# Waits that guard reuse of the two shared PSUM banks in the T and bias-row products of the pipelined attention-convolution kernel

A Trainium2 kernel in raw Bass, reviewed for correctness before it was run.

## The reference

~~~python
import numpy as np
import jax
import jax.numpy as jnp
def _softmax(x, axis=-1):
    return jax.nn.softmax(x, axis=axis)
def _gelu(x):
    return jax.nn.gelu(x, approximate=True)
def _silu(x):
    return jax.nn.silu(x)
def _sigmoid(x):
    return jax.nn.sigmoid(x)
def _layernorm(x, axis=-1, eps=1e-05):
    m = jnp.mean(x, axis=axis, keepdims=True)
    v = jnp.var(x, axis=axis, keepdims=True)
    return (x - m) / jnp.sqrt(v + eps)
def _scatter_add(tgt, idx, src, axis=0):
    return tgt.at[idx].add(src)
def _segment_sum(src, seg, n):
    return jax.ops.segment_sum(src, seg, n)
kernel_name = 'mk_conv_preact_d1_conv_nhwc16_r2_6c1e6b'
def setup_inputs(seed: int=0):
    np.random.seed(seed)
    _w = jnp.asarray
    def _rec_inputs():
        import jax
        import jax.numpy as jnp
        _gk = jax.random.key(seed)
        x = -0.0002928 + 1 * jax.random.normal(jax.random.fold_in(_gk, 1), (8, 256, 32, 16), jnp.float32)
        return x
    x = _rec_inputs()
    def _L0_conv_setup():
        import jax, jax.numpy as jnp
        import numpy as np
        B, S, C_IN, M = (8, 256, 32, 16)
        C_OUT, N_HEADS = (32, 8)
        C_H = C_OUT * N_HEADS
        def _mv_linear(x, W, b):
            return jnp.einsum('oc,bscm->bsom', W, x) + b[None, None, :, None]
        key = jax.random.key(seed)
        ks = jax.random.split(key, 9)
        scale = 0.02
        return {'x': jax.random.normal(ks[0], (B, S, C_IN, M), dtype=jnp.float32), 'Wq': jax.random.normal(ks[1], (C_H, C_IN), dtype=jnp.float32) * scale, 'bq': jnp.zeros((C_H,), dtype=jnp.float32), 'Wk': jax.random.normal(ks[2], (C_H, C_IN), dtype=jnp.float32) * scale, 'bk': jnp.zeros((C_H,), dtype=jnp.float32), 'Wv': jax.random.normal(ks[3], (C_H, C_IN), dtype=jnp.float32) * scale, 'bv': jnp.zeros((C_H,), dtype=jnp.float32), 'Wo': jax.random.normal(ks[4], (C_OUT, C_H), dtype=jnp.float32) * scale, 'bo': jnp.zeros((C_OUT,), dtype=jnp.float32)}
    _L0_conv_all = _L0_conv_setup()
    _L0_conv_in = {k: v for k, v in _L0_conv_all.items() if k in ('Wq', 'bq', 'Wk', 'bk', 'Wv', 'bv', 'Wo', 'bo')}
    del _L0_conv_all
    return {'x': x, 'L0_conv_Wq': _L0_conv_in['Wq'], 'L0_conv_bq': _L0_conv_in['bq'], 'L0_conv_Wk': _L0_conv_in['Wk'], 'L0_conv_bk': _L0_conv_in['bk'], 'L0_conv_Wv': _L0_conv_in['Wv'], 'L0_conv_bv': _L0_conv_in['bv'], 'L0_conv_Wo': _L0_conv_in['Wo'], 'L0_conv_bo': _L0_conv_in['bo']}
def reference(x, L0_conv_Wq, L0_conv_bq, L0_conv_Wk, L0_conv_bk, L0_conv_Wv, L0_conv_bv, L0_conv_Wo, L0_conv_bo):
    import jax
    import jax.numpy as jnp
    def _L0_conv_ref(x, Wq, bq, Wk, bk, Wv, bv, Wo, bo):
        import jax, jax.numpy as jnp
        import numpy as np
        B, S, C_IN, M = (8, 256, 32, 16)
        C_OUT, N_HEADS = (32, 8)
        C_H = C_OUT * N_HEADS
        def _mv_linear(x, W, b):
            return jnp.einsum('oc,bscm->bsom', W, x) + b[None, None, :, None]
        Q = _mv_linear(x, Wq, bq)
        K = _mv_linear(x, Wk, bk)
        V = _mv_linear(x, Wv, bv)
        Vp = jnp.transpose(V, (0, 3, 1, 2))
        Kt = jnp.transpose(K, (0, 3, 1, 2))
        Qp = jnp.transpose(Q, (0, 3, 2, 1))
        QK = Qp @ Kt
        A = jax.nn.softmax(QK, axis=-1)
        out = jnp.einsum('bmcC,bmsC->bsCm', A, Vp)
        return _mv_linear(out, Wo, bo)
    def _gn(v, G=8, eps=1e-05):
        B_, H_, W_, C_ = v.shape
        g = v.reshape(B_, H_, W_, G, C_ // G)
        m = jnp.mean(g, axis=(1, 2, 4), keepdims=True)
        s = jnp.var(g, axis=(1, 2, 4), keepdims=True)
        return ((g - m) / jnp.sqrt(s + eps)).reshape(v.shape)
    def _ln_c(v, eps=1e-06):
        m = jnp.mean(v, axis=-1, keepdims=True)
        s = jnp.var(v, axis=-1, keepdims=True)
        return (v - m) / jnp.sqrt(s + eps)
    def _ln_t(v, eps=1e-05):
        m = jnp.mean(v, axis=-1, keepdims=True)
        s = jnp.var(v, axis=-1, keepdims=True)
        return (v - m) / jnp.sqrt(s + eps)
    def _to_tokens(v):
        B_, H_, W_, C_ = v.shape
        return v.reshape(B_, H_ * W_, C_)
    def _from_tokens(t, like):
        return t.reshape(like.shape)
    x = x + _L0_conv_ref(_gn(x), L0_conv_Wq, L0_conv_bq, L0_conv_Wk, L0_conv_bk, L0_conv_Wv, L0_conv_bv, L0_conv_Wo, L0_conv_bo)
    return x
_drawn_inputs = setup_inputs
def setup_inputs(seed=0):
    import zlib
    import numpy as np
    out = dict(_drawn_inputs(seed))
    spreads = {'L0_conv_bq': (0.0, 0.388),
     'L0_conv_bk': (0.0, 0.338),
     'L0_conv_bv': (0.0, 0.1),
     'L0_conv_bo': (0.0, 0.1)}
    factors = {'L0_conv_Wq': 8.0, 'L0_conv_Wk': 3.111}
    for name, (base, spread) in spreads.items():
        noise = np.random.default_rng([zlib.crc32(name.encode()), seed]).standard_normal(out[name].shape)
        drawn = base * np.exp(spread * noise) if base else spread * noise
        out[name] = jnp.asarray(drawn.astype(out[name].dtype))
    for name, factor in factors.items():
        out[name] = (out[name] * factor).astype(out[name].dtype)
    return out
~~~

## The kernel before

This version deadlocked:

~~~text
DeadlockException: Deadlock detected!
simulate(): machine quiescent with 13 timeline(s) still parked — deadlock:
  core 0 I-133: parked on SemWait { wait: SyncWait { sync_type: semaphore, id: 128, ant_name: Some("parts_done"), wait_mode: sem_ge_reg, wait_value: None, wait_reg: Some("SP_tmp_130") }, receive_overhead_ns: 0 }
  core 0 I-1509: parked on SemWait { wait: SyncWait { sync_type: semaphore, id: 122, ant_name: Some("t23_mm"), wait_mode: sem_ge_reg, wait_value: None, wait_reg: Some("DVE_tmp_1492") }, receive_overhead_ns: 11 }
  core 0 I-1930: parked on SemWait { wait: SyncWait { sync_type: semaphore, id: 131, ant_name: Some("maxed"), wait_mode: sem_ge_reg, wait_value: None, wait_reg: Some("Activation_tmp_1927") }, receive_overhead_ns: 4 }
  core 0 I-2254: parked on SemWait { wait: SyncWait { sync_type: semaphore, id: 125, ant_name: Some("t23_done"), wait_mode: sem_ge_reg, wait_value: None, wait_reg: Some("Pool_tmp_2250") }, receive_overhead_ns: 8 }
  core 0 I-678: parked on DeviceAcquire { device: Engine { engine: PE, component: WAIT_STAGE }, role: OTHER, parts: DeviceParts { mask: 65535, mode: 0 } }
  core 0 I-678: parked on SemWait { wait: SyncWait { sync_type: semaphore, id: 145, ant_name: Some("yb_done"), wait_mode: sem_ge_reg, wait_value: None, wait_reg: Some("PE_tmp_675") }, receive_overhead_ns: 29 }
  core 0 I-679: parked on DeviceAcquire { device: Engine { engine: PE, component: WAIT_STAGE }, role: OTHER, parts: DeviceParts { mask: 65535, mode: 0 } }
[cut]
~~~

~~~python
import numpy as np
from contextlib import ExitStack
import concourse.bass as bass
from concourse import mybir
B, S, C, M = 8, 256, 32, 16
CH = 256
G = 8
P = 128
Q = P // C
T = M // Q
SC = S // P
HC = CH // P
PER_GROUP = S * C * (M // G)
EPS = 1e-5
LO = C
ST = 3 * C + 3
DIAG = 0
SAME = DIAG + C
MEAN = SAME + P
PICK = MEAN + 2 * P
ONES = PICK + M
LOMASK = ONES + C
OWN = LOMASK + 1
NCONST = OWN + Q
def shape_constants():
    p = np.arange(P)
    k = np.zeros((P, NCONST), np.float32)
    k[p, DIAG + p % C] = 1.0
    k[:, SAME:SAME + P] = (p[:, None] // (2 * C) == p[None, :] // (2 * C)) / PER_GROUP
    for hf in range(2):
        rows = (p // C) % 2 == hf
        k[rows, MEAN + hf * P:MEAN + (hf + 1) * P] = -1.0 / (PER_GROUP * C)
    for m in range(M):
        k[C * (m % Q) + m // Q, PICK + m] = 1.0
    k[:, ONES:ONES + C] = 1.0
    k[2 * C:3 * C, LOMASK] = -1.0
    k[3 * C + 2, LOMASK] = -1.0
    k[p, OWN + p // C] = 1.0
    return k
def build(nc, x_rows, x_cols, wq_stack, wk_rep, bk_rep, wv, wo, bv, bo_rep, consts, y_cols):
    f32 = mybir.dt.float32
    f32r = mybir.dt.float32r
    ALU = mybir.AluOpType
    ACT = mybir.ActivationFunctionType
    AX = mybir.AxisListType
    NS = 4
    AHEAD = 2
    RLAG = 2
    CLAG = 3
    NSTACK = 3 * Q + 3
    ctx = ExitStack()
    with ctx:
        def sb(name, shape, dt=f32):
            return ctx.enter_context(nc.sbuf_tensor(name, shape, dt))
        def bank(name):
            return ctx.enter_context(nc.psum_tensor(name, [P, 512], f32))
        def sem(name):
            return ctx.enter_context(nc.semaphore(name))
        k_sb = sb("k_sb", [P, NCONST])
        wq_raw = sb("wq_raw", [ST, CH])
        wq_hi = sb("wq_hi", [ST, CH], f32r)
        wq_st = sb("wq_st", [ST, CH], f32r)
        wk_sb = sb("wk_sb", [P, CH])
        bk_sb = sb("bk_sb", [P, CH])
        bk_all = sb("bk_all", [M, CH])
        wv_sb = sb("wv_sb", [P, HC, C])
        wo_sb = sb("wo_sb", [P, HC, C])
        wobv = sb("wobv", [P, HC, Q, C])
        bv_sb = sb("bv_sb", [P, HC])
        bo_sb = sb("bo_sb", [P, 1])
        half = sb("half", [P, T])
        xs = sb("xs", [P, SC, M, C])
        xT = sb("xT", [P, B, T, S])
        xc = sb("xc", [P, SC, M, C + 1])
        xcT = sb("xcT", [P, T, S])
        part = sb("part", [P, G // 2])
        nm = sb("nm", [P, G])
        nmT = sb("nmT", [P, B, T])
        gram = sb("gram", [P, T, C + 1])
        gdiag = sb("gdiag", [P, T, C])
        trace = sb("trace", [P, T])
        vare = sb("vare", [P, T])
        rs2 = sb("rs2", [P, T])
        rs = sb("rs", [P, B, T])
        rs_now = sb("rs_now", [P, T])
        gnorm = sb("gnorm", [P, T, C])
        ssum = sb("ssum", [P, T])
        gblk = sb("gblk", [P, T, Q, C])
        sblk = sb("sblk", [P, T, Q])
        t_sb = sb("t_sb", [P, T, CH])
        t_hi = sb("t_hi", [P, T, CH], f32r)
        t_lo = sb("t_lo", [P, T, CH], f32r)
        tb_sb = sb("tb_sb", [M, CH])
        tb_hi = sb("tb_hi", [M, CH], f32r)
        tb_lo = sb("tb_lo", [M, CH], f32r)
        stack = sb("stack", [ST, 2, M, CH], f32r)
        negmax = sb("negmax", [P, NS, HC])
        rowsum = sb("rowsum", [P, NS, HC])
        e_sb = sb("e_sb", [P, NS, HC, CH])
        recip = sb("recip", [P, T, Q, HC, C])
        a_sb = sb("a_sb", [P, CH])
        aT = sb("aT", [P, HC, M])
        ws = sb("ws", [P, HC, T, Q, C])
        wf = sb("wf", [P, T, C])
        wblk = sb("wblk", [P, T, Q, C])
        beff = sb("beff", [P, T])
        yb = sb("yb", [P, T, S])
        yo = sb("yo", [P, T, S])
        s_bank = [bank(f"s_bank{i}") for i in range(NS)]
        acc = bank("acc")
        bx = bank("bx")
        by = bank("by")
        bz = bank("bz")
        k_loaded = sem("k_loaded")
        w_loaded = sem("w_loaded")
        xs_loaded = sem("xs_loaded")
        xT_loaded = sem("xT_loaded")
        set_pool = sem("set_pool")
        set_dve = sem("set_dve")
        part_mm = sem("part_mm")
        part_done = sem("part_done")
        mean_mm = sem("mean_mm")
        mean_done = sem("mean_done")
        centred = sem("centred")
        gram_mm = sem("gram_mm")
        gram_done = sem("gram_done")
        diag_done = sem("diag_done")
        trace_done = sem("trace_done")
        var_mm = sem("var_mm")
        vare_done = sem("vare_done")
        var_done = sem("var_done")
        rs_done = sem("rs_done")
        pool_step = sem("pool_step")
        gblk_done = sem("gblk_done")
        t01_mm = sem("t01_mm")
        t23_mm = sem("t23_mm")
        tb_mm = sem("tb_mm")
        t01_done = sem("t01_done")
        t23_done = sem("t23_done")
        tb_done = sem("tb_done")
        hi_done = sem("hi_done")
        parts_done = sem("parts_done")
        stacked = sem("stacked")
        scores = sem("scores")
        maxed = sem("maxed")
        exped = sem("exped")
        inverted = sem("inverted")
        summed = sem("summed")
        acc_read = sem("acc_read")
        a_mm = sem("a_mm")
        a_done = sem("a_done")
        ws_done = sem("ws_done")
        xcT_done = sem("xcT_done")
        w_mm = sem("w_mm")
        wf_done = sem("wf_done")
        wblk_done = sem("wblk_done")
        y01_mm = sem("y01_mm")
        y23_mm = sem("y23_mm")
        yb_done = sem("yb_done")
        yo_done = sem("yo_done")
        y_stored = sem("y_stored")
        def after(eng, s, count):
            if not (isinstance(count, int) and count <= 0):
                eng.wait_ge(s, count)
        def settled(eng):
            eng.nop(nofuse=True)
        diag_m = k_sb[:, DIAG:DIAG + C]
        same_m = k_sb[:, SAME:SAME + P]
        pick_m = k_sb[:, PICK:PICK + M]
        own_m = k_sb[:, OWN:OWN + Q]
        ones_m = k_sb[:, ONES:ONES + C]
        block = ctx.enter_context(nc.Block())
        @block.sync
        def _(sp):
            def load_rows(j):
                after(sp, centred, j)
                settled(sp)
                after(sp, part_mm, j)
                settled(sp)
                sp.dma_start(xs[:, :, :, :], x_rows[bass.ds(j, 1)].rearrange("b (h p) m c -> p (b h) m c", p=P)
                             ).then_inc(xs_loaded, 16)
            def load_cols(j):
                sp.dma_start(xT[:, bass.ds(j, 1), :, :], x_cols[bass.ds(j, 1)].rearrange("b t p s -> p b t s")
                             ).then_inc(xT_loaded, 16)
            def stack_up(j, side):
                after(sp, scores, M * (j - 1))
                settled(sp)
                sp.wait_ge(parts_done, j + 1)
                settled(sp)
                for row, part_of in ((0, t_hi), (C, t_lo), (2 * C, t_hi)):
                    for q in range(Q):
                        dst = stack[row:row + C, side, q:M:Q, :]
                        sp.dma_start(dst.bitcast(f32), part_of[C * q:C * q + C, :, :].bitcast(f32)).then_inc(stacked, 16)
                for row, part_of in ((3 * C, tb_hi), (3 * C + 1, tb_lo), (3 * C + 2, tb_hi)):
                    dst = stack[row:row + 1, side, :, :]
                    sp.dma_start(dst.bitcast(f32), part_of[:, :].bitcast(f32)).then_inc(stacked, 16)
            def store(j):
                sp.wait_ge(yo_done, j + 1)
                settled(sp)
                sp.dma_start(y_cols[bass.ds(j, 1)].rearrange("b t p s -> p b t s"), yo[:, None, :, :]
                             ).then_inc(y_stored, 16)
            sp.dma_start(k_sb[:, :], consts).then_inc(k_loaded, 16)
            load_rows(0)
            for dst, src in ((wk_sb, wk_rep), (bk_sb, bk_rep), (wq_raw, wq_stack),
                             (bv_sb, bv), (bo_sb, bo_rep)):
                sp.dma_start(dst[:, :], src).then_inc(w_loaded, 16)
            for dst, src in ((wv_sb, wv), (wo_sb, wo)):
                sp.dma_start(dst[:, :, :], src.rearrange("(h p) c -> p h c", p=P)).then_inc(w_loaded, 16)
            load_rows(1)
            stack_up(0, 0)
            def element(b, side, stat, nxt, out):
                load_cols(b)
                if nxt:
                    stack_up(b + 1, side)
                if stat:
                    load_rows(b + 2)
                if out:
                    store(b - 1)
            element(0, 1, True, True, False)
            with sp.Fori(1, B - 2) as b:
                element(b, (b + 1) % 2, True, True, True)
            element(B - 2, (B - 1) % 2, False, True, True)
            element(B - 1, 0, False, False, True)
            store(B - 1)
            sp.wait_ge(y_stored, 16 * B)
        @block.tensor
        def _(pe):
            def sum_rows(j):
                pe.wait_ge(xs_loaded, 16 * (j + 1))
                after(pe, t01_done, j)
                for ch in range(SC):
                    for hf in range(2):
                        k = 2 * ch + hf
                        mm = nc.tensor.matmul(bx[C * k:C * k + C, 0:CH], ones_m,
                                              xs[:, ch, 8 * hf:8 * hf + 8, :].rearrange("p m c -> p (m c)"),
                                              start=True, stop=True)
                mm.then_inc(part_mm, 1)
            def mean(j):
                pe.wait_ge(part_done, j + 1)
                for hf in range(2):
                    mm = nc.tensor.matmul(bx[:, 4 * hf:4 * hf + 4], k_sb[:, MEAN + P * hf:MEAN + P * hf + P],
                                          part[:, :], start=True, stop=True)
                mm.then_inc(mean_mm, 1)
            def gram_of(j):
                pe.wait_ge(mean_done, j + 1)
                pe.wait_ge(centred, j + 1)
                for t in range(T):
                    for ch in range(SC):
                        for q in range(Q):
                            mm = nc.tensor.matmul(bx[C * q:C * q + C, (C + 1) * t:(C + 1) * (t + 1)],
                                                  xc[:, ch, Q * t + q, 0:C], xc[:, ch, Q * t + q, :],
                                                  start=(ch == 0), stop=(ch == SC - 1))
                mm.then_inc(gram_mm, 1)
            def variance(j):
                pe.wait_ge(gram_done, j + 1)
                pe.wait_ge(trace_done, j + 1)
                nc.tensor.matmul(bx[:, 0:T], same_m, trace[:, :], start=True, stop=True).then_inc(var_mm, 1)
            def t_product(j, first, dst, done):
                pe.wait_ge(gblk_done, j + 1)
                if first == 0:
                    pe.wait_ge(vare_done, j + 1)
                else:
                    after(pe, yb_done, T * (j - 1))
                for i in range(2):
                    mm = nc.tensor.matmul(dst[:, CH * i:CH * i + CH],
                                          gblk[:, first + i].rearrange("p q c -> p (q c)"), wk_sb[:, :],
                                          start=True, stop=True)
                mm.then_inc(done, 1)
            def tb_product(j):
                pe.wait_ge(gblk_done, j + 1)
                after(pe, yb_done, T * (j - 1))
                nc.tensor.matmul(by[0:M, 0:CH], sblk[:, :, :].rearrange("p t q -> p (t q)"), wk_sb[:, :],
                                 start=True, stop=True).then_inc(tb_mm, 1)
            def score(b, p, side):
                pe.wait_ge(stacked, 16 * NSTACK * (b + 1))
                n = M * b + p
                after(pe, exped, n - NS + 1)
                settled(pe)
                for h in range(HC):
                    mm = nc.tensor.matmul(s_bank[p % NS][:, CH * h:CH * h + CH], wq_st[:, P * h:P * h + P],
                                          stack[:, side, p, :], start=True, stop=True)
                mm.then_inc(scores, 1)
            def column_sums(b, p):
                t, q = p // Q, p % Q
                pe.wait_ge(inverted, M * b + p + 1)
                if p == 0:
                    after(pe, acc_read, b)
                for h in range(HC):
                    mm = nc.tensor.matmul(acc[C * q:C * q + C, 0:CH], recip[:, t, q, h, :],
                                          e_sb[:, p % NS, h, :],
                                          start=(t == 0 and h == 0), stop=(t == T - 1 and h == HC - 1))
                mm.then_inc(summed, 1)
            def a_columns(j):
                pe.wait_ge(acc_read, j + 1)
                after(pe, tb_done, min(j + 2, B) if isinstance(j, int) else j + 2)
                for h in range(HC):
                    mm = nc.tensor.matmul(by[:, M * h:M * h + M], a_sb[:, P * h:P * h + P], pick_m,
                                          start=True, stop=True)
                mm.then_inc(a_mm, 1)
            def weights(j):
                pe.wait_ge(a_done, j + 1)
                pe.wait_ge(ws_done, j + 1)
                for h in range(HC):
                    for q in range(Q):
                        nc.tensor.matmul(by[C * q:C * q + C, 0:T * C], wv_sb[:, h, :], ws[:, h, :, q, :],
                                         start=(h == 0), stop=(h == HC - 1))
                for h in range(HC):
                    mm = nc.tensor.matmul(by[:, P:P + M], wobv[:, h].rearrange("p q c -> p (q c)"), aT[:, h, :],
                                          start=(h == 0), stop=(h == HC - 1))
                mm.then_inc(w_mm, 1)
            def y_product(j, first, dst, done):
                pe.wait_ge(wblk_done, j + 1)
                pe.wait_ge(wf_done, j + 1)
                pe.wait_ge(xcT_done, j + 1)
                if first:
                    after(pe, t23_done, min(j + 2, B) if isinstance(j, int) else j + 2)
                for i in range(2):
                    mm = nc.tensor.matmul(dst[:, S * i:S * i + S],
                                          wblk[:, first + i].rearrange("p q c -> p (q c)"), xcT[:, first + i, :],
                                          start=True, stop=True)
                mm.then_inc(done, 1)
            def element(b, side, stat, nxt, out, last=False):
                for p in range(M):
                    if p + AHEAD < M:
                        score(b, p + AHEAD, side)
                    elif nxt:
                        score(b + 1, p + AHEAD - M, 1 - side)
                    if p >= CLAG:
                        column_sums(b, p - CLAG)
                    elif out:
                        column_sums(b - 1, p - CLAG + M)
                    if nxt and p == 2:
                        t_product(b + 1, 0, bx, t01_mm)
                    if nxt and p == 3:
                        t_product(b + 1, 2, bz, t23_mm)
                    if nxt and p == 4:
                        tb_product(b + 1)
                    if stat and p == 5:
                        sum_rows(b + 2)
                    if out and p == 6:
                        a_columns(b - 1)
                    if stat and p == 7:
                        mean(b + 2)
                    if out and p == 9:
                        weights(b - 1)
                    if stat and p == 10:
                        gram_of(b + 2)
                    if out and p == 12:
                        y_product(b - 1, 0, by, y01_mm)
                    if out and p == 13:
                        y_product(b - 1, 2, bz, y23_mm)
                    if stat and p == 13:
                        variance(b + 2)
            def statistics(j):
                sum_rows(j)
                mean(j)
                gram_of(j)
                variance(j)
            pe.wait_ge(k_loaded, 16)
            pe.wait_ge(set_pool, 1)
            statistics(0)
            pe.wait_ge(w_loaded, 16 * 7)
            pe.wait_ge(set_dve, 2)
            t_product(0, 0, bx, t01_mm)
            t_product(0, 2, bz, t23_mm)
            tb_product(0)
            statistics(1)
            for p in range(AHEAD):
                score(0, p, 0)
            element(0, 0, True, True, False)
            with pe.Fori(1, B - 2) as b:
                element(b, b % 2, True, True, True)
            element(B - 2, (B - 2) % 2, False, True, True)
            element(B - 1, (B - 1) % 2, False, False, True)
            for p in range(M - CLAG, M):
                column_sums(B - 1, p)
            a_columns(B - 1)
            weights(B - 1)
            y_product(B - 1, 0, by, y01_mm)
            y_product(B - 1, 2, bz, y23_mm)
        @block.vector
        def _(dve):
            def sum_groups(j):
                dve.wait_ge(part_mm, j + 1)
                nc.vector.tensor_reduce(part[:, :], bx[:, 0:CH].rearrange("p (g e) -> p g e", g=G // 2),
                                        op=ALU.add, axis=AX.X).then_inc(part_done, 1)
            def read_mean(j):
                dve.wait_ge(mean_mm, j + 1)
                after(dve, centred, j)
                nc.vector.tensor_copy(nm[:, :], bx[:, 0:G])
                means = bx[:, 0:G].rearrange("p (t k) -> p t k", k=2)
                for k in range(2):
                    rows = slice(2 * C * k, 2 * C * (k + 1))
                    last = nc.vector.tensor_copy(nmT[rows, bass.ds(j, 1), :], means[rows, None, :, k])
                last.then_inc(mean_done, 1)
            def read_gram(j):
                dve.wait_ge(gram_mm, j + 1)
                after(dve, gblk_done, j)
                nc.vector.tensor_copy(gram[:, :, :].rearrange("p t c -> p (t c)"),
                                      bx[:, 0:T * (C + 1)]).then_inc(gram_done, 1)
                dve.wait_ge(diag_done, j + 1)
                nc.vector.tensor_reduce(trace[:, :], gdiag[:, :, :], op=ALU.add, axis=AX.X).then_inc(trace_done, 1)
            def read_variance(j):
                dve.wait_ge(var_mm, j + 1)
                nc.vector.tensor_scalar(vare[:, :], bx[:, 0:T], EPS, None, ALU.add).then_inc(vare_done, 1)
                dve.wait_ge(vare_done, j + 1)
                nc.vector.reciprocal(rs2[:, :], vare[:, :]).then_inc(var_done, 1)
            def read_t(j, first, src, ready, done):
                dve.wait_ge(ready, j + 1)
                dve.wait_ge(gblk_done, j + 1)
                after(dve, parts_done, j)
                for i in range(2):
                    last = nc.vector.scalar_tensor_tensor(t_sb[:, first + i, :], bk_sb[:, :],
                                                          ssum[:, first + i:first + i + 1],
                                                          src[:, CH * i:CH * i + CH], ALU.mult, ALU.add)
                last.then_inc(done, 1)
            def read_tb(j):
                dve.wait_ge(tb_mm, j + 1)
                after(dve, parts_done, j)
                nc.vector.tensor_tensor(tb_sb[:, :], by[0:M, 0:CH], bk_all[:, :], ALU.add).then_inc(tb_done, 1)
            def maximum(b, p):
                dve.wait_ge(scores, M * b + p + 1)
                nc.vector.tensor_reduce(negmax[:, p % NS, :],
                                        s_bank[p % NS][:, :].rearrange("p (h n) -> p h n", h=HC),
                                        op=ALU.max, axis=AX.X, negate=True).then_inc(maxed, 1)
            def invert(b, p):
                t, q = p // Q, p % Q
                dve.wait_ge(exped, M * b + p + 1)
                nc.vector.reciprocal(recip[:, t, q, :, t], rowsum[:, p % NS, :]).then_inc(inverted, 1)
            def read_acc(j):
                dve.wait_ge(summed, M * (j + 1))
                after(dve, a_mm, j)
                nc.vector.tensor_copy(a_sb[:, :], acc[:, 0:CH]).then_inc(acc_read, 1)
            def read_a(j):
                dve.wait_ge(a_mm, j + 1)
                after(dve, w_mm, j)
                nc.vector.tensor_copy(aT[:, :, :].rearrange("p h m -> p (h m)"),
                                      by[:, 0:HC * M]).then_inc(a_done, 1)
            def read_weights(j):
                dve.wait_ge(w_mm, j + 1)
                dve.wait_ge(rs_done, j + 1)
                after(dve, wblk_done, j)
                after(dve, yb_done, T * j)
                nc.vector.tensor_tensor(wf[:, :, :], by[:, 0:T * C].rearrange("p (t c) -> p t c", t=T),
                                        rs[:, bass.ds(j, 1), :].rearrange("p b t -> p (b t)")[:, :, None]
                                        .to_broadcast([P, T, C]), ALU.mult)
                for q in range(Q):
                    rows = slice(C * q, C * q + C)
                    bias = by[rows, P:P + M].rearrange("p (t q) -> p t q", q=Q)[:, :, q]
                    last = nc.vector.tensor_scalar(beff[rows, :], bias, bo_sb[rows, :], None, ALU.add)
                last.then_inc(wf_done, 1)
            def element(b, stat, nxt, out):
                for p in range(M):
                    maximum(b, p)
                    if p >= RLAG:
                        invert(b, p - RLAG)
                    elif out:
                        invert(b - 1, p - RLAG + M)
                    if out and p == 3:
                        read_acc(b - 1)
                    if nxt and p == 3:
                        read_t(b + 1, 0, bx, t01_mm, t01_done)
                    if nxt and p == 4:
                        read_t(b + 1, 2, bz, t23_mm, t23_done)
                    if nxt and p == 5:
                        read_tb(b + 1)
                    if stat and p == 6:
                        sum_groups(b + 2)
                    if out and p == 7:
                        read_a(b - 1)
                    if stat and p == 8:
                        read_mean(b + 2)
                    if out and p == 10:
                        read_weights(b - 1)
                    if stat and p == 11:
                        read_gram(b + 2)
                    if stat and p == 14:
                        read_variance(b + 2)
            def statistics(j):
                sum_groups(j)
                read_mean(j)
                read_gram(j)
                read_variance(j)
            dve.wait_ge(w_loaded, 16 * 7)
            dve.wait_ge(k_loaded, 16)
            nc.vector.tensor_copy(wq_hi[:, :], wq_raw[:, :]).then_inc(set_dve, 1)
            dve.wait_ge(set_dve, 1)
            nc.vector.scalar_tensor_tensor(wq_st[:, :], wq_hi[:, :].bitcast(f32), k_sb[0:ST, LOMASK:LOMASK + 1],
                                           wq_raw[:, :], ALU.mult, ALU.add).then_inc(set_dve, 1)
            dve.wait_ge(set_pool, 1)
            statistics(0)
            read_t(0, 0, bx, t01_mm, t01_done)
            read_t(0, 2, bz, t23_mm, t23_done)
            read_tb(0)
            statistics(1)
            element(0, True, True, False)
            with dve.Fori(1, B - 2) as b:
                element(b, True, True, True)
            element(B - 2, False, True, True)
            element(B - 1, False, False, True)
            for p in range(M - RLAG, M):
                invert(B - 1, p)
            read_acc(B - 1)
            read_a(B - 1)
            read_weights(B - 1)
        @block.scalar
        def _(act):
            def exponentials(b, p):
                n = M * b + p
                act.wait_ge(maxed, n + 1)
                after(act, summed, n - NS + 1)
                for h in range(HC):
                    last = nc.scalar.activation(e_sb[:, p % NS, h, :], s_bank[p % NS][:, CH * h:CH * h + CH],
                                                ACT.Exp, bias=negmax[:, p % NS, h:h + 1],
                                                accum_out=rowsum[:, p % NS, h:h + 1])
                last.then_inc(exped, 1)
            def read_y(j, first, src, ready):
                act.wait_ge(ready, j + 1)
                after(act, yo_done, j)
                for i in range(2):
                    nc.scalar.activation(yb[:, first + i, :], src[:, S * i:S * i + S], ACT.Identity,
                                         bias=beff[:, first + i:first + i + 1]).then_inc(yb_done, 1)
            def element(b, out):
                for p in range(M):
                    exponentials(b, p)
                    if out and p == 13:
                        read_y(b - 1, 0, by, y01_mm)
                    if out and p == 14:
                        read_y(b - 1, 2, bz, y23_mm)
            nc.scalar.preload_act_table(ACT.Exp)
            element(0, False)
            with act.Fori(1, B - 2) as b:
                element(b, True)
            element(B - 2, True)
            element(B - 1, True)
            read_y(B - 1, 0, by, y01_mm)
            read_y(B - 1, 2, bz, y23_mm)
        @block.gpsimd
        def _(pool):
            def centre_rows(j):
                pool.wait_ge(mean_done, j + 1)
                pool.wait_ge(xs_loaded, 16 * (j + 1))
                after(pool, gram_mm, j)
                for ch in range(SC):
                    shift = nm[:, :, None, None].to_broadcast([P, G, M // G, C])
                    last = nc.gpsimd.tensor_tensor(
                        xc[:, ch, :, 0:C].rearrange("p (g k) c -> p g k c", g=G),
                        xs[:, ch, :, :].rearrange("p (g k) c -> p g k c", g=G), shift, ALU.add)
                last.then_inc(centred, 1)
            def diagonal(j):
                pool.wait_ge(gram_done, j + 1)
                after(pool, trace_done, j)
                nc.gpsimd.tensor_tensor(gdiag[:, :, :], gram[:, :, 0:C],
                                        diag_m[:, None, :].to_broadcast([P, T, C]), ALU.mult
                                        ).then_inc(diag_done, 1)
            def blocks(j):
                pool.wait_ge(var_done, j + 1)
                nc.gpsimd.tensor_tensor(rs_now[:, :], vare[:, :], half[:, :], ALU.pow).then_inc(pool_step, 1)
                nc.gpsimd.tensor_tensor(gnorm[:, :, :], gram[:, :, 0:C],
                                        rs2[:, :, None].to_broadcast([P, T, C]), ALU.mult).then_inc(pool_step, 1)
                pool.wait_ge(pool_step, 3 * j + 2)
                after(pool, t01_mm, j)
                after(pool, t23_mm, j)
                after(pool, tb_mm, j)
                after(pool, t23_done, j)
                settled(pool)
                nc.gpsimd.tensor_tensor(ssum[:, :], gram[:, :, C], rs_now[:, :], ALU.mult).then_inc(pool_step, 1)
                nc.gpsimd.tensor_copy(rs[:, bass.ds(j, 1), :], rs_now[:, None, :]).then_inc(rs_done, 1)
                nc.gpsimd.tensor_tensor(gblk[:, :, :, :], gnorm[:, :, None, :].to_broadcast([P, T, Q, C]),
                                        own_m[:, None, :, None].to_broadcast([P, T, Q, C]), ALU.mult)
                pool.wait_ge(pool_step, 3 * j + 3)
                nc.gpsimd.tensor_tensor(sblk[:, :, :], ssum[:, :, None].to_broadcast([P, T, Q]),
                                        own_m[:, None, :].to_broadcast([P, T, Q]), ALU.mult).then_inc(gblk_done, 1)
            def parts(j):
                pool.wait_ge(t01_done, j + 1)
                pool.wait_ge(t23_done, j + 1)
                pool.wait_ge(tb_done, j + 1)
                after(pool, stacked, 16 * NSTACK * j)
                settled(pool)
                nc.gpsimd.tensor_copy(t_hi[:, :, :], t_sb[:, :, :])
                nc.gpsimd.tensor_copy(tb_hi[:, :], tb_sb[:, :]).then_inc(hi_done, 1)
                pool.wait_ge(hi_done, j + 1)
                nc.gpsimd.tensor_tensor(t_lo[:, :, :], t_sb[:, :, :], t_hi[:, :, :].bitcast(f32), ALU.subtract)
                nc.gpsimd.tensor_tensor(tb_lo[:, :], tb_sb[:, :], tb_hi[:, :].bitcast(f32), ALU.subtract
                                        ).then_inc(parts_done, 1)
            def centre_cols(j):
                pool.wait_ge(xT_loaded, 16 * (j + 1))
                pool.wait_ge(mean_done, j + 1)
                after(pool, y23_mm, j)
                settled(pool)
                shift = nmT[:, bass.ds(j, 1), :].rearrange("p b t -> p (b t)")[:, :, None].to_broadcast([P, T, S])
                nc.gpsimd.tensor_tensor(xcT[:, :, :], xT[:, bass.ds(j, 1), :, :].rearrange("p b t s -> p (b t) s"),
                                        shift, ALU.add).then_inc(xcT_done, 1)
            def scale_wo(j):
                pool.wait_ge(a_done, j + 1)
                after(pool, w_mm, j)
                nc.gpsimd.tensor_tensor(ws[:, :, :, :, :].rearrange("p h t q c -> p h (t q) c"),
                                        wo_sb[:, :, None, :].to_broadcast([P, HC, M, C]),
                                        aT[:, :, :, None].to_broadcast([P, HC, M, C]), ALU.mult
                                        ).then_inc(ws_done, 1)
            def weight_blocks(j):
                pool.wait_ge(wf_done, j + 1)
                after(pool, y23_mm, j)
                settled(pool)
                nc.gpsimd.tensor_tensor(wblk[:, :, :, :], wf[:, :, None, :].to_broadcast([P, T, Q, C]),
                                        own_m[:, None, :, None].to_broadcast([P, T, Q, C]), ALU.mult
                                        ).then_inc(wblk_done, 1)
            def residual(j):
                pool.wait_ge(yb_done, T * (j + 1))
                after(pool, y_stored, 16 * j)
                settled(pool)
                nc.gpsimd.tensor_tensor(yo[:, :, :], yb[:, :, :],
                                        xT[:, bass.ds(j, 1), :, :].rearrange("p b t s -> p (b t) s"), ALU.add
                                        ).then_inc(yo_done, 1)
            nc.gpsimd.memset(recip[:, :, :, :, :], 0.0)
            nc.gpsimd.memset(half[:, :], -0.5)
            nc.gpsimd.memset(xc[:, :, :, C:C + 1], 1.0)
            pool.wait_ge(w_loaded, 16 * 7)
            nc.gpsimd.tensor_scalar(bk_all[:, :], bk_sb[0:M, :], float(S), 0.0, ALU.mult, ALU.add)
            for h in range(HC):
                last = nc.gpsimd.tensor_scalar(wobv[:, h], wo_sb[:, h, None, :].to_broadcast([P, Q, C]),
                                               bv_sb[:, h:h + 1], 0.0, ALU.mult, ALU.add)
            last.then_inc(set_pool, 1)
            centre_rows(0)
            diagonal(0)
            blocks(0)
            parts(0)
            centre_rows(1)
            diagonal(1)
            blocks(1)
            def element(b, stat, nxt, out):
                if nxt:
                    parts(b + 1)
                if out:
                    centre_cols(b - 1)
                    scale_wo(b - 1)
                if stat:
                    centre_rows(b + 2)
                if out:
                    weight_blocks(b - 1)
                if stat:
                    diagonal(b + 2)
                    blocks(b + 2)
                if out:
                    residual(b - 1)
            element(0, True, True, False)
            with pool.Fori(1, B - 2) as b:
                element(b, True, True, True)
            element(B - 2, False, True, True)
            element(B - 1, False, False, True)
            centre_cols(B - 1)
            scale_wo(B - 1)
            weight_blocks(B - 1)
            residual(B - 1)
def kernel(x, L0_conv_Wq, L0_conv_bq, L0_conv_Wk, L0_conv_bk, L0_conv_Wv, L0_conv_bv, L0_conv_Wo, L0_conv_bo):
    import concourse.bacc as bacc
    from concourse.bass_utils import run_bass_kernel_spmd
    x, wq, bq, wk, bk, wv, bv, wo, bo = (np.asarray(a) for a in (
        x, L0_conv_Wq, L0_conv_bq, L0_conv_Wk, L0_conv_bk, L0_conv_Wv, L0_conv_bv, L0_conv_Wo, L0_conv_bo))
    arrays = {
        "x_rows": x.transpose(0, 1, 3, 2),
        "x_cols": x.transpose(0, 3, 2, 1).reshape(B, T, P, S),
        "wq_stack": np.concatenate([wq.T] * 3 + [bq[None]] * 3),
        "wk_rep": np.concatenate([wk.T] * Q),
        "bk_rep": np.broadcast_to(bk, (P, CH)),
        "wv": wv,
        "wo": wo.T,
        "bv": bv.reshape(HC, P).T,
        "bo_rep": np.tile(bo, Q)[:, None],
        "consts": shape_constants(),
    }
    arrays = {name: np.ascontiguousarray(a) for name, a in arrays.items()}
    nc = bacc.Bacc("TRN2", target_bir_lowering=False, num_devices=1)
    args = [nc.dram_tensor(name, a.shape, mybir.dt.from_np(a.dtype), kind="ExternalInput").ap()
            for name, a in arrays.items()]
    y = nc.dram_tensor("y_cols", (B, T, P, S), mybir.dt.float32, kind="ExternalOutput").ap()
    build(nc, *args, y)
    r = run_bass_kernel_spmd(nc, [arrays], core_ids=[0])
    return r.results[0]["y_cols"].reshape(B, M, C, S).transpose(0, 3, 2, 1)
~~~

## The change

The kernel pipelines eight batch elements over five engines. While the scores of element b run, the tensor engine also forms the T products and bias row of element b+1, the statistics of element b+2 and the output of element b-1. Banks `by` and `bz` serve both the T side and the output side, so a product for element j may write only after the scalar engine has evacuated the output that last used the bank. The change asks for the outputs through element j-3, the last ones issued before that point, in place of an output that the same trip issues later.

~~~diff
--- before.py
+++ after.py
@@ -259,17 +259,17 @@
                 pe.wait_ge(gblk_done, j + 1)
                 if first == 0:
                     pe.wait_ge(vare_done, j + 1)
                 else:
-                    after(pe, yb_done, T * (j - 1))
+                    after(pe, yb_done, T * (j - 2))
                 for i in range(2):
                     mm = nc.tensor.matmul(dst[:, CH * i:CH * i + CH],
                                           gblk[:, first + i].rearrange("p q c -> p (q c)"), wk_sb[:, :],
                                           start=True, stop=True)
                 mm.then_inc(done, 1)
             def tb_product(j):
                 pe.wait_ge(gblk_done, j + 1)
-                after(pe, yb_done, T * (j - 1))
+                after(pe, yb_done, T * (j - 2))
                 nc.tensor.matmul(by[0:M, 0:CH], sblk[:, :, :].rearrange("p t q -> p (t q)"), wk_sb[:, :],
                                  start=True, stop=True).then_inc(tb_mm, 1)
             def score(b, p, side):
                 pe.wait_ge(stacked, 16 * NSTACK * (b + 1))
~~~

## The check

The check is the build for the chip, then a run in the instruction-level simulator with its race detector on. The run must end, and the outputs must be finite and agree with the reference within bounds. The ways it can end:

A. it passes
B. a data race: two accesses to the same memory (SBUF, PSUM or DRAM) that nothing orders, a PSUM bank conflict among them
C. a semaphore race: a wait that different increments can meet, or an increment or clear that is not ordered with a wait and can change what the wait sees
D. deadlock or hang: instructions wait on each other for ever, whether the build finds the cycle, the simulator stops, or the run times out
E. NaN or inf turns up in an output or on the way
F. wrong values: finite, but they differ from the reference by more than the check allows
G. a read of memory that was never written or still holds another tile's data, or an access out of bounds
H. the build refuses the kernel: no space, an operand or instruction that the hardware rules do not allow, or a check of the builder such as low-precision accumulation
I. the chip stops the program with an error

## The review, before the run

**The edited waits.** In trip b, `t_product(b+1, 2, bz, ...)` runs at p=3 and `tb_product(b+1)` at p=4. The old wait was `T*b`, which needs `read_y(b-1)`. Its matmul is issued at p=12 of the same trip, hence the cycle. The new wait is `T*(b-1)`, met by `read_y(b-2)` at p=13/14 of the trip before. `yb_done` rises by 4 per element, so the units agree. Integer counts -8 and -4 are skipped, and b=1 gives 0. The last use of both banks was `y_product(b-2)`, so the value is right.

**Deadlock, steady trip.** At p=5 PE waits for `xs_loaded` of b+2. SP issues that load after `stack_up(b+1)`, which needs `parts(b+1)`, which needs `read_tb(b+1)` (DVE p=5), fed by PE p=4. No cycle. `a_columns` p=6, `read_a` p=7, `weights` p=9, `read_weights` p=10, `weight_blocks`, `y_product` p=12 and `read_y` p=13 all point forward. `score` and `column_sums` lag enough. Trips 6, 7 and the tail also close.

**Found safe.**
- `stack`: two sides; `after(sp, scores, M * (j - 1))` covers reuse. `stacked` is 15 DMAs, and `parts(j)` waits for all of the previous set.
- `s_bank`, `negmax`, `rowsum`, `e_sb`: four slots, closed by `exped` and `summed`.
- `bx`: the chain through `t01_done`, `part_done`, `mean_done`, `gram_done` and `vare_done` is complete.
- `bz`: `y_product` waits for `t23_done` only to j+2, but its `wblk_done` wait follows `parts(b+1)` on Pool, which waited for b+2.
- `xs`, `xc`, `gram`, `wf`, `beff`, `yb`, `yo`: each writer waits for its last reader.
- Algebra, block-diagonal layouts, hi/lo split and accumulation flags check out.

**Bank `by`, the least trusted place.** Each trip, `tb_product(b+1)` writes `by[0:M, 0:CH]`, DVE reads it in `read_tb(b+1)`, then `a_columns(b-1)` writes `by[:, 0:32]`. The guard is `after(pe, tb_done, min(j + 2, B) ...)` with j=b-1, so it asks for b+1. `read_tb(b+1)` raises `tb_done` to b+2. The guard is one short and already met by the previous trip's read.

In trips 1 to 5 an accident covers this: `sum_rows(b+2)` at p=5 waits for `xs_loaded`, whose load SP issues after `parts_done >= b+2`, and `parts` waited for `tb_done >= b+2`.

Trip 6 is `element(B - 2, (B - 2) % 2, False, True, True)`. With `stat` false there is no `sum_rows`, but `tb_product(7)` still runs. `a_columns(5)` asks for min(7, 8)=7; the read that matters makes it 8. PE's other waits by then include `exped >= 101`, `inverted >= 100` and `acc_read >= 6`. DVE issues `maximum(6,4)`, `invert(6,3)` and `read_acc(5)` before `read_tb(7)`, so none orders that read before the write. PE write and DVE read share partitions 0–15, columns 0–31 of one bank. The PSUM page of the Trainium skill treats such a pair as a collision.

In practice `column_sums(6,3)` may delay the write past the read, so values could survive, but nothing orders the two. The earlier run stopped in trip 1 and never reached this code.

**Second doubt: `xT_loaded`.** SP issues `load_cols(b)` without a wait on `xT_loaded` for `load_cols(b-1)`, and `centre_cols(b-1)` waits for `16 * b`. The DMA page of the skill says two DMAs in flight on one semaphore can fill such a count together. A strict checker could object in trip 1. It depends on whether one queue's completions count as ordered.

**Chances.** A 12, B 50, C 25, D 4, E 1, F 4, G 1, H 2, I 1.

Forecast: B.

## The result

The version failed with a data race.

~~~text
PsumBankConflict: PSUM bank conflict (core 0): PE WRITE(by) and the earlier DVE READ(by) both use PSUM bank 6, partitions 0-31, and nothing orders them: the earlier instruction is DVE instruction #344 and engine PE is only synchronized with DVE instructions through #343. Two engines may not access one 2048-byte PSUM bank within the same 32-partition quadrant at the same time, reads included and whether or not their bytes overlap (here partitions 0-15 on DVE and 0-127 on PE): the bank is one single-ported RAM per partition and the hardware does not arbitrate. On trn2 the NEFF runs to completion and NRT reports TRAINIUM_NC_ERROR_TYPE_PSUM_COLLISION (NRT_EXEC_COMPLETED_WITH_ERR, code 1004), a colliding read can return corrupted data and a colliding Activation or DVE write is mostly dropped; measured for every pairing of a PE write, an Activation read or write and a DVE read or write in one block, clean across quadrants and across banks. Order the two with a semaphore wait, or put them on different banks. (neuron-cc's scheduler fences such pairs, in a pass concourse does not run; Tile serializes the accesses to each PSUM bank.)
Prior Instruction I-1670 : DVE TensorTensor wait:S[parts_done]>=7 out=[dt.float32@tb_sb_set:[[256, 16], [1, 256]]] in=[dt.float32@by_set:[[512, 16], [1, 256]], dt.float32@bk_all_set:[[256, 16], [1, 256]]] op=AluOpType.add  update:S[tb_done]++1
Current Instruction I-1034 :  PE Matmult wait:S[tb_done]>=7 out=[dt.float32@by_set:[[512, 128], [1, 16]]] in=[dt.float32@k_sb_set+416:[[469, 128], [1, 16]], dt.float32@a_sb_set:[[256, 128], [1, 128]]] start_tensor_calc=True stop_tensor_calc=True tile_size=(128, 128) tile_position=(0, 0) 
~~~

## The repair

A later version passed the same check. Against the failing version:

~~~diff
--- before.py
+++ after.py
@@ -180,6 +180,8 @@
                 sp.dma_start(xs[:, :, :, :], x_rows[bass.ds(j, 1)].rearrange("b (h p) m c -> p (b h) m c", p=P)
                              ).then_inc(xs_loaded, 16)
             def load_cols(j):
+                after(sp, xcT_done, j)
+                settled(sp)
                 sp.dma_start(xT[:, bass.ds(j, 1), :, :], x_cols[bass.ds(j, 1)].rearrange("b t p s -> p b t s")
                              ).then_inc(xT_loaded, 16)
             def stack_up(j, side):
@@ -209,9 +211,9 @@
             load_rows(1)
             stack_up(0, 0)
             def element(b, side, stat, nxt, out):
-                load_cols(b)
                 if nxt:
                     stack_up(b + 1, side)
+                load_cols(b)
                 if stat:
                     load_rows(b + 2)
                 if out:
@@ -292,7 +294,7 @@
                 mm.then_inc(summed, 1)
             def a_columns(j):
                 pe.wait_ge(acc_read, j + 1)
-                after(pe, tb_done, min(j + 2, B) if isinstance(j, int) else j + 2)
+                after(pe, tb_done, min(j + 3, B) if isinstance(j, int) else j + 3)
                 for h in range(HC):
                     mm = nc.tensor.matmul(by[:, M * h:M * h + M], a_sb[:, P * h:P * h + P], pick_m,
                                           start=True, stop=True)
@@ -313,7 +315,7 @@
                 pe.wait_ge(wf_done, j + 1)
                 pe.wait_ge(xcT_done, j + 1)
                 if first:
-                    after(pe, t23_done, min(j + 2, B) if isinstance(j, int) else j + 2)
+                    after(pe, t23_done, min(j + 3, B) if isinstance(j, int) else j + 3)
                 for i in range(2):
                     mm = nc.tensor.matmul(dst[:, S * i:S * i + S],
                                           wblk[:, first + i].rearrange("p q c -> p (q c)"), xcT[:, first + i, :],
~~~

## Which parts matter

Each of these was run through the same check:

- the repair without its part at lines 212 to 215 (from `load_cols(b)`) of the failing version: passed the check
- the repair without its part at lines 316 to 316 (from `after(pe, t23_done, min(j + 2, B) if isinstance(j, int) else j + 2)`) of the failing version: passed the check
- only the part of the repair at lines 295 to 295 (from `after(pe, tb_done, min(j + 2, B) if isinstance(j, int) else j + 2)`) of the failing version: failed with a semaphore race ("SemaphoreRace: SP (I-286) increments semaphore 103:xT_loaded from 112 to 128 and is not ordered after Pool (I-2370)'s wait for it >= 112, which can be met by SP (I-263) (incremented it to 112) and also by this update: on hardware the wait may pass after either.")
- the repair without its part at lines 183 to 183 (from `sp.dma_start(xT[:, bass.ds(j, 1), :, :], x_cols[bass.ds(j, 1)].rearran`) of the failing version: failed with a semaphore race ("SemaphoreRace: SP (I-286) increments semaphore 103:xT_loaded from 112 to 128 and is not ordered after Pool (I-2370)'s wait for it >= 112, which can be met by SP (I-282) (incremented it to 112) and also by this update: on hardware the wait may pass after either.")
- only the part of the repair at lines 183 to 183 (from `sp.dma_start(xT[:, bass.ds(j, 1), :, :], x_cols[bass.ds(j, 1)].rearran`) of the failing version: failed with a data race, as before
- only the part of the repair at lines 212 to 215 (from `load_cols(b)`) of the failing version: failed with a data race, as before

## Why

**The fault.** Bank `by` holds the bias row of element b+1 and then the column picks of element b-1, in the same trip. On PE, `tb_product(b + 1)` writes `by[0:M, 0:CH]` at p = 4. DVE empties it in `read_tb(b + 1)` at p = 5. PE then writes `by[:, M * h:M * h + M]` in `a_columns(b - 1)` at p = 6. The only guard meant to hold that write behind the read is

`after(pe, tb_done, min(j + 2, B) if isinstance(j, int) else j + 2)`

with j = b - 1, so it asks for b + 1. `read_tb(k)` raises `tb_done` to k + 1, so the read of b + 1 makes it b + 2. The guard is one short; `read_tb(b)` of the trip before already meets it.

**The instructions in the message.** The DVE one waits for `parts_done` >= 7. `read_tb(j)` waits for j, so this is `read_tb(7)`, which runs in `element(B - 2, False, True, True)`. The matmul reads `k_sb` at 416, which is `PICK` (32 + 128 + 256), and waits for `tb_done` >= 7. Only j = 5 gives 7, so it is `a_columns(5)`, h = 0, in the same trip 6. The read needed there makes the count 8.

**Why nothing else orders them.** At p = 6, PE runs `column_sums(6, 3)`, which waits for `inverted` >= 16·6 + 4 = 100. That is `invert(6, 3)`, the DVE operation directly before `read_tb(7)`. This fits the tool's #343 and #344, if those numbers run consecutively. The later waits of that trip come after `a_columns`.

**Why the loop trips escape.** In trips 1 to 5, `sum_rows(b + 2)` at p = 5 waits for a load that SP issues after `parts_done` reaches b + 2. `parts(b + 1)` itself waited for `tb_done` >= b + 2. Trip 6 has `stat` false, so this cover is gone.

The edited waits themselves are sound. The guard in `a_columns` was already short in the version before, whose run stopped in a deadlock before it could report this.

**The repair.** `min(j + 3, B)` in `a_columns` asks for 8 in trip 6 and b + 2 in every loop trip. It cures the fault: PE now waits for the very read it must follow. Alone, it moved the failure to a semaphore race. Line 183 alone, or lines 212–215 alone, left the data race as before.

That next failure is separate. Pool's wait for `xT_loaded` >= 112 is `centre_cols(6)`, and the step from 112 to 128 is `load_cols(7)`, issued without regard to that wait. `after(sp, xcT_done, j)` in `load_cols` holds load 7 until `centre_cols(6)` has run, hence until its wait has passed. The repair without this part failed, so it is needed, though it has nothing to do with the bank conflict.

The move of `load_cols(b)` below `stack_up`, and `j + 3` on `t23_done` in `y_product`, are not singly needed by the check: the repair passed with either one left out and the other kept. Lines 183 and 295 together, without both others, were not run.

**Not settled.** The evidence does not show why the checker objects to `xT_loaded` only at 112. It also does not show how close in time the read and the write of `by` come. The tool calls the DVE read the earlier one.

## On a chip

It could do harm, if timing lets the accesses meet: the Trainium skill's PSUM page says a PE write and a DVE read at once in one bank and quadrant raise an error (status 1004) and can give the reader wrong data. By the code, a late read would also find columns 0 to 31 of the bias row overwritten. Whether they meet depends on timing that no run here measures: on PE the matmuls of `column_sums(6, 3)` run between the wait for `invert(6, 3)` and that write.

## The review in hindsight

The forecast was right, and so were the place, the trip and the cause. The deciding step was to put numbers on the unedited guard: "The guard is one short and already met by the previous trip's read." It then asked what covers the gap in trips 1 to 5 and noticed that trip 6 loses `sum_rows`.

The second doubt, `xT_loaded`, was a real fault too. The review named an early trip: "A strict checker could object in trip 1". By the code the wait and the next load are unordered there as well, but the runs show the objection at the step from 112 to 128, which is `load_cols(7)` against `centre_cols(6)`, and only once the bank conflict is gone. The finding that `bz` is safe in spite of its short `t23_done` guard agrees with the run that left that line unrepaired and passed.

## What to carry to other kernels

After a deadlock is removed, recheck the waits the stopped run never reached, including those the edit does not touch. For each guard on a reused PSUM bank, compute the count the last reader leaves behind and compare it with the count the next writer asks for. Do this separately for peeled first and last trips: a guard that is one short can be hidden by another chain of waits that a flag such as `stat` switches off. Where a wait counts on one DMA while a later DMA raises the same semaphore, check that the later one is issued only after that wait has passed, or after its issuer has itself waited for the first DMA; otherwise either may be able to meet the count, and the checker can report a semaphore race.
